# A change to a kernel

A Trainium2 kernel in Tile. Each change is traced through the code before it is run; then its result is given, and at the end why.

## The inputs

From the reference program:

~~~python
kernel_name = 'mk_prb_d1_jaxref_r4_6372e9'
_drawn_inputs = setup_inputs
def setup_inputs(seed: int=0):
    np.random.seed(seed)
    _w = jnp.asarray
    def _L0_attn_setup():
        import jax, jax.numpy as jnp
        import numpy as np
        EMBED_DIM = 256
        NUM_HEADS = 16
        HEAD_DIM = EMBED_DIM // NUM_HEADS
        NUM_FEATS = 64
        YAT_EPS = 0.1
        BATCH = 4
        SEQ = 1024
        def _spherical_features(x, projection):
            x_norm = x / (jnp.linalg.norm(x, axis=-1, keepdims=True) + 1e-08)
            proj = jnp.einsum('bhsd,hfd->bhsf', x_norm, projection)
            return jax.nn.relu(proj) + YAT_EPS
        key = jax.random.key(seed)
        ks = jax.random.split(key, 6)
        s = 1.0 / np.sqrt(EMBED_DIM)
        return {'x': jax.random.normal(ks[0], (BATCH, SEQ, EMBED_DIM), jnp.float32), 'Wq': jax.random.normal(ks[1], (EMBED_DIM, EMBED_DIM), jnp.float32) * s, 'bq': jnp.zeros((EMBED_DIM,), jnp.float32), 'Wk': jax.random.normal(ks[2], (EMBED_DIM, EMBED_DIM), jnp.float32) * s, 'bk': jnp.zeros((EMBED_DIM,), jnp.float32), 'Wv': jax.random.normal(ks[3], (EMBED_DIM, EMBED_DIM), jnp.float32) * s, 'bv': jnp.zeros((EMBED_DIM,), jnp.float32), 'Wo': jax.random.normal(ks[4], (EMBED_DIM, EMBED_DIM), jnp.float32) * s, 'bo': jnp.zeros((EMBED_DIM,), jnp.float32), 'projection': jax.random.normal(ks[5], (NUM_HEADS, NUM_FEATS, HEAD_DIM), jnp.float32)}
    _L0_attn_in = _L0_attn_setup()
    def _L0_ffn_setup():
        import jax, jax.numpy as jnp
        import numpy as np
        NUM_EXPERTS = 8
        TOP_K = 2
        CAP_RATIO = 1.25
        INIT_STD = 0.02
        key = jax.random.key(seed)
        k1, k2, k3, k4 = jax.random.split(key, 4)
        B, T, H, F = (4, 512, 256, 1024)
        x = jax.random.normal(k1, (B, T, H), jnp.float32)
        router_w = jax.random.normal(k2, (NUM_EXPERTS, H), jnp.float32) * INIT_STD
        w1 = jax.random.normal(k3, (NUM_EXPERTS, H, F), jnp.float32) * INIT_STD
        w2 = jax.random.normal(k4, (NUM_EXPERTS, F, H), jnp.float32) * INIT_STD
        return {'x': x, 'router_w': router_w, 'w1': w1, 'w2': w2}
    _L0_ffn_in = _L0_ffn_setup()
    _d = {'L0_attn_x': _L0_attn_in['x'], 'L0_attn_Wq': _L0_attn_in['Wq'], 'L0_attn_bq': _L0_attn_in['bq'], 'L0_attn_Wk': _L0_attn_in['Wk'], 'L0_attn_bk': _L0_attn_in['bk'], 'L0_attn_Wv': _L0_attn_in['Wv'], 'L0_attn_bv': _L0_attn_in['bv'], 'L0_attn_Wo': _L0_attn_in['Wo'], 'L0_attn_bo': _L0_attn_in['bo'], 'L0_attn_projection': _L0_attn_in['projection'], 'L0_ffn_router_w': _L0_ffn_in['router_w'], 'L0_ffn_w1': _L0_ffn_in['w1'], 'L0_ffn_w2': _L0_ffn_in['w2']}
    _x0 = _d['L0_attn_x']
    _d['L0_attn_x'] = jax.random.normal(jax.random.fold_in(jax.random.key(seed), 1), (8, 1024, 256), dtype=_x0.dtype)
    del _x0
    return _d
def setup_inputs(seed=0):
    import zlib
    import numpy as np
    out = dict(_drawn_inputs(seed))
    spreads = {'L0_attn_bq': (0.0, 0.8),
     'L0_attn_bk': (0.0, 0.8),
     'L0_attn_bv': (0.0, 0.1),
     'L0_attn_bo': (0.0, 0.1)}
    factors = {'L0_attn_Wq': 5.889, 'L0_attn_Wk': 5.289, 'L0_attn_Wv': 2.89, 'L0_attn_projection': 8.0}
    for name, (base, spread) in spreads.items():
        noise = np.random.default_rng([zlib.crc32(name.encode()), seed]).standard_normal(out[name].shape)
        drawn = base * np.exp(spread * noise) if base else spread * noise
        out[name] = jnp.asarray(drawn.astype(out[name].dtype))
    for name, factor in factors.items():
        out[name] = (out[name] * factor).astype(out[name].dtype)
    return out
~~~

## The kernel

This version passes the check below.

~~~python
from contextlib import ExitStack
import concourse.bass as bass
import concourse.tile as tile
from concourse.ap import dram_disjoint_views
from concourse import mybir
from concourse.engine_type import EngineType
from concourse.masks import make_identity
from concourse._compat import with_exitstack
F32 = mybir.dt.float32
F32R = mybir.dt.float32r
BF16 = mybir.dt.bfloat16
I32 = mybir.dt.int32
AF = mybir.ActivationFunctionType
ALU = mybir.AluOpType
AX = mybir.AxisListType
P = 128
B, S, D = 8, 1024, 256
NTOK = B * S
H, HD, NF = 16, 16, 64
E, FF = 8, 1024
CAP = int(1.25 * NTOK * 2 / E) + 1
TPE = -(-CAP // P)
SLOTS = TPE * P
TPH = 4
HB = NTOK // (TPH * P)
QKV_N = 3 * D + E
RT = 8
DUMP = 4 * P
NV1 = 9
NKP = 3
KACT = True
QDVE = False
NFC = FF // P
T1 = 16
DLY = (0.5, 1.5, 0.5)
OB = 1
SKEW = 2
SYNC = mybir.DependencyInfo(mybir.DependencyClass.Sync, mybir.DependencyReason.DATA)
@with_exitstack
def kernel_body(
    ctx: ExitStack,
    tc: tile.TileContext,
    x: bass.AP,
    xT: bass.AP,
    wf: bass.AP,
    bqk: bass.AP,
    bv: bass.AP,
    Wo: bass.AP,
    bo: bass.AP,
    proj: bass.AP,
    w1: bass.AP,
    w2: bass.AP,
    out: bass.AP,
):
    nc = tc.nc
    dram = ctx.enter_context(tc.tile_pool(name="dram", bufs=1, space=bass.MemoryType.DRAM))
    xn_d = dram.tile([NTOK + DUMP, D], F32, name="xn_d")
    tbl = dram.tile([E * SLOTS, 2], I32, name="tbl")
    const = ctx.enter_context(tc.tile_pool(name="const", bufs=1))
    ident = const.tile([P, P], F32, name="ident")
    make_identity(nc, ident)
    cnt_f = const.tile([P, E], F32, name="cnt_f")
    nc.vector.memset(cnt_f, 0.0)
    def split(dst_hi, dst_lo, src, neg=False, hi_eng=None):
        sc = -1.0 if neg else 1.0
        nc.scalar.mul(dst_hi, src, sc)
        if neg:
            nc.vector.scalar_tensor_tensor(
                dst_lo, src, -1.0, dst_hi.bitcast(F32), ALU.mult, ALU.subtract
            )
        else:
            nc.vector.tensor_tensor(dst_lo, src, dst_hi.bitcast(F32), ALU.subtract)
    psA = ctx.enter_context(tc.tile_pool(name="psA", bufs=2, space=bass.MemoryType.PSUM))
    psB = ctx.enter_context(tc.tile_pool(name="psB", bufs=5, space=bass.MemoryType.PSUM))
    psC = ctx.enter_context(tc.tile_pool(name="psC", bufs=1, space=bass.MemoryType.PSUM))
    nc.scalar.preload_act_table_set("natural_log_exp_and_others")
    tblv = dram_disjoint_views(tbl, 2 * RT)
    outv = dram_disjoint_views(out, 4)
    cstack = ctx.enter_context(ExitStack())
    astack = ctx.enter_context(ExitStack())
    cc = cstack.enter_context(tc.tile_pool(name="cc", bufs=1))
    keep = cstack.enter_context(tc.tile_pool(name="keep", bufs=6))
    ac = astack.enter_context(tc.tile_pool(name="ac", bufs=1, side="right"))
    wk = astack.enter_context(tc.tile_pool(name="wk", bufs=2, side="right"))
    def rsqrt(dst, v, n, tag):
        l = wk.tile([P, n], F32, tag=tag + "l", name="rs_l")
        nc.scalar.activation(l, v, AF.Ln)
        r = wk.tile([P, n], F32, tag=tag + "r", name="rs_r")
        nc.scalar.activation(r, l, AF.Exp, scale=-0.5)
        t = wk.tile([P, n], F32, tag=tag + "t", name="rs_t")
        nc.vector.tensor_tensor(t, r, r, ALU.mult)
        nc.vector.scalar_tensor_tensor(t, t, -0.5, v, ALU.mult, ALU.mult)
        nc.vector.scalar_tensor_tensor(dst, t, 1.5, r, ALU.add, ALU.mult)
    lns = {}
    def tiles(ap, hb):
        return ap[hb * TPH * P : (hb + 1) * TPH * P, :].rearrange("(t p) d -> p t d", p=P)
    def stage_l(hb):
        xt = wk.tile([P, TPH, D], F32, tag="xt", name="xt", bufs=3)
        nc.sync.dma_start(xt, tiles(x, hb))
        st = wk.tile([P, TPH, 6], F32, tag="st", name="st")
        mv = wk.tile([P, TPH, 2], F32, tag="mv", name="mv")
        for t in range(TPH):
            nc.vector.bn_stats(st[:, t, :], xt[:, t, :])
            nc.vector.bn_aggr(mv[:, t, :], st[:, t, :])
        ve = wk.tile([P, TPH], F32, tag="ve", name="ve")
        nc.vector.tensor_scalar(ve, mv[:, :, 1], 1e-5, None, ALU.add)
        rstd = keep.tile([P, TPH], F32, tag="rstd", name="rstd")
        rsqrt(rstd, ve, TPH, "ln")
        nmr = keep.tile([P, TPH], F32, tag="nmean", name="nmean")
        nc.vector.scalar_tensor_tensor(nmr, mv[:, :, 0], -1.0, rstd, ALU.mult, ALU.mult)
        lns[hb] = rstd, nmr
        yield 0.5
        for t in range(TPH):
            nc.scalar.activation(
                xt[:, t, :], xt[:, t, :], AF.Identity, bias=nmr[:, t : t + 1], scale=rstd[:, t : t + 1]
            )
        nc.sync.dma_start(tiles(xn_d, hb), xt)
        yield 0.5
    whi = ac.tile([P, 2, QKV_N], F32R, name="whi")
    wlo = ac.tile([P, 2, QKV_N], F32R, name="wlo")
    bbc = ac.tile([P, 2 * D], F32, name="bbc")
    ufull = ac.tile([P, P], BF16, name="ufull")
    ustr = ac.tile([P, P], BF16, name="ustr")
    wexp = ac.tile([P, RT, E], F32, name="wexp")
    v1s = [ac.tile([P, H, 32], F32, name=f"v1_{i}") for i in range(NV1)]
    kps = [ac.tile([P, H, NF + 1], F32, name=f"kp_{i}") for i in range(NKP)]
    wohi = cc.tile([P, 2, D], F32R, name="wohi")
    wolo = cc.tile([P, 2, D], F32R, name="wolo")
    bobc = cc.tile([P, D], F32, name="bobc")
    phi = cc.tile([P, 4, D], F32R, name="phi")
    plo = cc.tile([P, 4, D], F32R, name="plo")
    c01 = cc.tile([P, 1], F32, name="c01")
    nums = [cc.tile([P, 8, 32], F32, name=f"num_{i}") for i in range(2)]
    dens = [cc.tile([P, 8, 32], F32, name=f"den_{i}") for i in range(2)]
    qts = {}
    kvp = {}
    nds = {}
    lgs = {}
    ents = {}
    qks = {}
    def rows(hb, tp):
        xw = wk.tile([P, 2, 2 * P], F32, tag="xw", name="xw", bufs=2)
        xhi = wk.tile([P, 2, 2 * P], F32R, tag="xhi", name="xhi", bufs=3)
        xlo = wk.tile([P, 2, 2 * P], F32R, tag="xlo", name="xlo", bufs=2)
        r0 = (hb * TPH + 2 * tp) * P
        nc.sync.dma_start(xw, xT[:, r0 : r0 + 2 * P].rearrange("(k p) n -> p k n", p=P))
        split(xhi, xlo, xw)
        xts[hb, tp] = xhi, xlo
    xts = {}
    def stage_a(hb):
        if hb == 0:
            rows(0, 0)
        b, hh = divmod(hb, 2)
        rstd = lns[hb][0]
        qk = wk.tile([P, TPH, 2 * D], F32, tag="qk", name="qk", bufs=3)
        if hh == 0:
            lgs[b] = wk.tile([P, RT, E], F32, tag="lg", name="lg")
        lg = lgs[b]
        ss = wk.tile([P, TPH, 2 * H], F32, tag="ss", name="ss")
        for tp in range(TPH // 2):
            xhi, xlo = xts.pop((hb, tp))
            for i in range(2):
                if i == 1 and tp == 0:
                    rows(hb, 1)
                    yield 0.4
                if i == 0 and tp == 1 and hb + 1 < HB:
                    rows(hb + 1, 0)
                    yield 0.4
                t = 2 * tp + i
                pqk = psB.tile([P, 512], F32, tag="mm", name="pqk")
                pv = psB.tile([P, 512], F32, tag="mm", name="pv")
                n = 0
                for k in range(2):
                    for a, w in ((xhi, whi), (xhi, wlo), (xlo, whi)):
                        c = slice(i * P, (i + 1) * P)
                        nc.tensor.matmul(pqk, a[:, k, c], w[:, k, 0:512], start=n == 0, stop=n == 5)
                        nc.tensor.matmul(pv[:, : D + E], a[:, k, c], w[:, k, 512:], start=n == 0, stop=n == 5)
                        n += 1
                    yield 1.0
                r = rstd[:, t : t + 1]
                nc.vector.scalar_tensor_tensor(qk[:, t, :], pqk, r, bbc, ALU.mult, ALU.add)
                v1 = v1s[(hb * TPH + t) % NV1]
                nc.scalar.mul(v1[:, :, 0:HD], pv[:, :D].rearrange("p (h d) -> p h d", d=HD), r)
                nc.scalar.mul(lg[:, hh * TPH + t, :], pv[:, D : D + E], r)
                sq = wk.tile([P, 512], F32, tag="sq", name="sq")
                nc.scalar.activation(sq, qk[:, t, :], AF.Square)
                nc.vector.tensor_reduce(
                    ss[:, t, :], sq.rearrange("p (h d) -> p h d", d=HD), axis=AX.X, op=ALU.add
                )
        sv = ss.rearrange("p t h -> p (t h)")
        nc.vector.tensor_scalar(sv, sv, 1e-30, None, ALU.max)
        rs = wk.tile([P, TPH * 2 * H], F32, tag="rs", name="rs")
        rsqrt(rs, sv, TPH * 2 * H, "nm")
        rn = wk.tile([P, TPH, 2 * H], F32, tag="rn", name="rn")
        nv = rn.rearrange("p t h -> p (t h)")
        nc.scalar.activation(nv, rs, AF.Ln, scale=1e-8, bias=1.0)
        nc.scalar.activation(nv, nv, AF.Exp, scale=-1.0)
        nc.gpsimd.tensor_tensor(nv, nv, rs, ALU.mult)
        for g in (slice(H, 2 * H), slice(0, H)):
            for t in range(TPH):
                q3 = qk[:, t, :].rearrange("p (h d) -> p h d", d=HD)[:, g, :]
                nc.gpsimd.tensor_tensor(q3, q3, rn[:, t, g].unsqueeze(2).to_broadcast([P, H, HD]), ALU.mult)
        qks[hb] = qk
    with tc.tile_pool(name="ini", bufs=1) as ini:
        wst = ini.tile([P, 2, QKV_N], F32, name="wst")
        for k in range(2):
            nc.sync.dma_start(wst[:, k, :], wf[k * P : (k + 1) * P, :])
        one = ini.tile([P, P], F32, name="one")
        nc.vector.memset(one, 1.0 / D)
        rows(0, 0)
        l0 = stage_l(0)
        next(l0)
        for v1 in v1s:
            nc.gpsimd.memset(v1, 0.0)
            nc.gpsimd.memset(v1[:, :, 16:17], 1.0)
        for kp in kps:
            nc.gpsimd.memset(kp[:, :, NF : NF + 1], 1.0)
        for c in (slice(0, 512), slice(512, QKV_N)):
            n = c.stop - c.start
            pm = psB.tile([P, 512], F32, tag="mm", name="pm")
            for k in range(2):
                nc.tensor.matmul(pm[:, :n], one, wst[:, k, c], start=k == 0, stop=k == 1)
            for k in range(2):
                nc.vector.tensor_tensor(wst[:, k, c], wst[:, k, c], pm[:, :n], ALU.subtract)
                split(whi[:, k, c], wlo[:, k, c], wst[:, k, c])
        nc.sync.dma_start(bbc, bqk.partition_broadcast(P))
        for _ in l0:
            pass
        for _ in stage_l(1):
            pass
        for _ in stage_a(0):
            pass
        prs = ini.tile([P, 4, D], F32, name="prs")
        nc.sync.dma_start(prs, proj)
        split(phi, plo, prs)
        wost = ini.tile([P, 2, D], F32, name="wost")
        nc.sync.dma_start(wost, Wo.rearrange("(k p) n -> p k n", p=P))
        nc.sync.dma_start(bobc, bo.partition_broadcast(P))
        bvc = ini.tile([P, 2], F32, name="bvc")
        nc.sync.dma_start(bvc, bv.rearrange("(k p) -> p k", p=P), allow_slow_non_contiguous=True)
        nc.vector.memset(c01, 0.1)
        for i in range(2):
            nc.gpsimd.memset(nums[i], 0.0)
            nc.gpsimd.memset(dens[i], 0.0)
        nc.vector.memset(ufull, 1.0)
        nc.gpsimd.memset(ustr, 0.0)
        nc.gpsimd.affine_select(
            ustr, ustr, pattern=[[-1, P]], compare_op=ALU.is_ge, fill=1.0, base=0, channel_multiplier=1
        )
        wexp_i = ini.tile([P, RT, E], I32, name="wexp_i")
        nc.gpsimd.iota(wexp_i, pattern=[[0, RT], [-1, E]], base=E, channel_multiplier=0)
        nc.vector.tensor_copy(wexp, wexp_i)
        tinit = ini.tile([P, E, TPE, 2], I32, name="tinit")
        nc.gpsimd.memset(tinit, 0)
        for t in range(TPE):
            nc.gpsimd.iota(
                tinit[:, :, t, 0], pattern=[[0, E]], base=NTOK + t % 4 * P, channel_multiplier=1
            )
        nc.sync.dma_start(tbl.rearrange("(e p t) c -> p e t c", e=E, p=P), tinit)
        zrow = ini.tile([P, 4, D], F32, name="zrow")
        nc.gpsimd.memset(zrow, 0.0)
        for a in (xn_d, out):
            nc.sync.dma_start(a[NTOK : NTOK + DUMP, :].rearrange("(t p) d -> p t d", p=P), zrow)
        split(wohi, wolo, wost, neg=True)
        bvf = ini.tile([P, 2, P], F32, name="bvf")
        nc.vector.tensor_copy(bvf, bvc.unsqueeze(2).to_broadcast([P, 2, P]))
        pbv = psB.tile([P, 512], F32, tag="mm", name="pbv")
        for k in range(2):
            nc.tensor.matmul(pbv[:, :D], bvf[:, k, :], wost[:, k, :], start=k == 0, stop=k == 1)
        nc.vector.tensor_tensor(bobc, bobc, pbv[:, :D], ALU.add)
    wc = cstack.enter_context(tc.tile_pool(name="wc", bufs=2, reuse_waits="tile"))
    def stage_r(b):
        lg = lgs.pop(b)
        tok0 = b * RT * P
        N3 = [P, RT, E]
        def w3(name):
            return wk.tile(N3, F32, tag="r_" + name, name="r_" + name)
        def w2t(name):
            return wk.tile([P, RT], F32, tag="r_" + name, name="r_" + name)
        def bc(a):
            return a.unsqueeze(2).to_broadcast(N3)
        def pick(l, m, name):
            nc.vector.tensor_reduce(m, l, axis=AX.X, op=ALU.max)
            s = w3("s" + name)
            nc.vector.tensor_tensor(s, l, bc(m), ALU.is_equal)
            nc.vector.tensor_tensor(s, s, wexp, ALU.mult)
            iw = w2t("iw" + name)
            nc.vector.tensor_reduce(iw, s, axis=AX.X, op=ALU.max)
            oh = w3("oh" + name)
            nc.vector.tensor_tensor(oh, s, bc(iw), ALU.is_equal)
            return iw, oh
        m1, m2 = w2t("m1"), w2t("m2")
        iw1, oh1 = pick(lg, m1, "1")
        yield 1
        l2 = w3("l2")
        nc.vector.scalar_tensor_tensor(l2, oh1, -3.0e38, lg, ALU.mult, ALU.add)
        iw2, oh2 = pick(l2, m2, "2")
        yield 1
        ex = w3("ex")
        nc.vector.tensor_tensor(ex, lg, bc(m1), ALU.subtract)
        nc.scalar.activation(ex, ex, AF.Exp)
        se = w2t("se")
        nc.vector.tensor_reduce(se, ex, axis=AX.X, op=ALU.add)
        nc.vector.reciprocal(se, se)
        nc.vector.tensor_tensor(ex, ex, bc(se), ALU.mult)
        pr = wk.tile([P, 2, RT], F32, tag="r_pr", name="r_pr")
        tmp = w3("tmp")
        for i, oh in enumerate((oh1, oh2)):
            nc.vector.tensor_tensor(tmp, ex, oh, ALU.mult)
            nc.vector.tensor_reduce(pr[:, i, :], tmp, axis=AX.X, op=ALU.add)
        dn = w2t("dn")
        nc.vector.tensor_tensor(dn, pr[:, 0, :], pr[:, 1, :], ALU.add)
        nc.vector.reciprocal(dn, dn)
        ent = wk.tile([P, RT, 2, 2], I32, tag="r_ent", name="r_ent")
        nc.gpsimd.iota(ent[:, :, :, 0], pattern=[[P, RT], [0, 2]], base=tok0, channel_multiplier=1)
        for i in range(2):
            nc.vector.tensor_tensor(ent[:, :, i, 1].bitcast(F32), pr[:, i, :], dn, ALU.mult)
        yield 1
        am = wk.tile(N3, BF16, tag="r_am", name="r_am")
        nc.vector.tensor_tensor(am, oh1, oh2, ALU.add)
        pp = psA.tile([P, 512], F32, tag="tr", name="pp")
        W = (RT + 1) * E
        nc.tensor.matmul(pp[:, : RT * E], ustr, am.rearrange("p t e -> p (t e)"), start=True, stop=False, skip_group_check=True)
        for t in range(RT):
            n = RT - t
            nc.tensor.matmul(
                pp[:, (t + 1) * E : W].rearrange("p (n e) -> p n e", e=E),
                ufull,
                am[:, t : t + 1, :].to_broadcast([P, n, E]),
                start=False,
                stop=t == RT - 1,
                skip_group_check=True,
            )
        yield 1
        rk = w3("rk")
        nc.vector.tensor_tensor(
            rk,
            pp[:, : RT * E].rearrange("p (t e) -> p t e", e=E),
            cnt_f.unsqueeze(1).to_broadcast(N3),
            ALU.add,
        )
        nc.vector.tensor_tensor(cnt_f, cnt_f, pp[:, RT * E : W], ALU.add)
        rr = wk.tile([P, 2, RT], F32, tag="r_rr", name="r_rr")
        for i, oh in enumerate((oh1, oh2)):
            nc.vector.tensor_tensor(tmp, rk, oh, ALU.mult)
            nc.vector.tensor_reduce(rr[:, i, :], tmp, axis=AX.X, op=ALU.add)
        yield 1
        ri = wk.tile([P, 2, RT], I32, tag="r_ri", name="r_ri")
        nc.vector.tensor_copy(ri, rr)
        lo = wk.tile([P, 2, RT], I32, tag="r_lo", name="r_lo")
        nc.vector.tensor_scalar(lo, ri, P - 1, None, ALU.bitwise_and)
        nc.vector.tensor_scalar(ri, ri, 7, None, ALU.logical_shift_right)
        ad = wk.tile([P, 2, RT], F32, tag="r_ad", name="r_ad")
        nc.vector.scalar_tensor_tensor(ad, lo, float(TPE), ri, ALU.mult, ALU.add)
        for i, iw in enumerate((iw1, iw2)):
            nc.vector.scalar_tensor_tensor(ad[:, i, :], iw, -float(SLOTS), ad[:, i, :], ALU.mult, ALU.add)
        nc.vector.tensor_scalar(rr, rr, float(CAP), 65536.0, ALU.is_ge, ALU.mult)
        adr = wk.tile([P, 2, RT], I32, tag="r_adr", name="r_adr")
        nc.vector.scalar_tensor_tensor(adr, ad, float(E * SLOTS), rr, ALU.add, ALU.add)
        yield 1
        ents[b] = adr, ent
    def stage_t(b):
        adr, ent = ents.pop(b)
        for t in range(RT):
            for i in range(2):
                yield 0.5
                nc.gpsimd.indirect_dma_start(
                    tblv[2 * t + i][:, :],
                    bass.IndirectOffsetOnAxis(ap=adr[:, i, t : t + 1], axis=0),
                    ent[:, t, i, :],
                    None,
                    bounds_check=E * SLOTS - 1,
                    oob_is_err=False,
                )
                yield 0.5
    def stage_b(hb):
        b, hh = divmod(hb, 2)
        qk = qks.pop(hb)
        if hh == 0:
            kvp[b] = psC.tile([P, 4, NF + 1], F32, tag="kv", name="kv")
        kts = []
        qts[hb] = []
        def stacks(c):
            pt = psA.tile([P, TPH, P], F32, tag="tr", name="pqkt")
            for t in range(TPH):
                nc.tensor.transpose(pt[:, t, :], qk[:, t, c * P : (c + 1) * P], ident)
            for i in range(2):
                if c < 2:
                    s = wc.tile([P, TPH, P], F32R, tag="qt", name="qt", bufs=12)
                    qts[hb].append(s)
                else:
                    s = wk.tile([P, TPH, P], F32R, tag="kt", name="kt", bufs=5)
                    kts.append(s)
                hi, lo = slice(64 * i, 64 * i + 64), slice(64 - 64 * i, 128 - 64 * i)
                nc.scalar.copy(s[hi], pt[hi])
                nc.vector.tensor_tensor(s[lo], pt[hi], s[hi].bitcast(F32), ALU.subtract)
        def kv(t):
            v1 = v1s[(hb * TPH + t) % NV1]
            kp = kps[(hb * TPH + t) % NKP]
            tt = hh * TPH + t
            for g in range(4):
                for j in range(4):
                    h = 2 * (4 * (g // 2) + j) + g % 2
                    nc.tensor.matmul(
                        kvp[b][32 * j : 32 * j + 32, g, :],
                        v1[:, h, :],
                        kp[:, h, :],
                        start=tt == 0 and g == 0,
                        stop=tt == 7 and g == 3,
                        skip_group_check=True,
                    )
        stacks(2)
        yield 0.43
        stacks(3)
        yield 0.43 + DLY[2]
        for t in range(TPH):
            kp = kps[(hb * TPH + t) % NKP]
            for s2 in range(2):
                pf = psB.tile([P, 2, D], F32, tag="mm", name="pf")
                for i in range(2):
                    s = 2 * s2 + i
                    nc.tensor.matmul(pf[:, i, :], kts[s][:, t, :], phi[:, s, :], start=True, stop=False)
                    nc.tensor.matmul(pf[:, i, :], kts[s][:, t, :], plo[:, s, :], start=False, stop=True)
                dst = kp[:, 8 * s2 : 8 * s2 + 8, 0:NF]
                src = pf.rearrange("p i (h f) -> p (i h) f", f=NF)
                if s2 == 0 or KACT:
                    nc.scalar.activation(dst, src, AF.Relu)
                else:
                    nc.vector.tensor_scalar(dst, src, 0.0, None, ALU.max)
                yield 0.43
            if t > 0:
                kv(t - 1)
                yield 1.03
            if t in (0, 2):
                stacks(t // 2)
                yield 0.43
        kv(TPH - 1)
        if hh == 1:
            nds[b] = kv_done(b)
        yield 1.03
    def kv_done(b):
        num, den = nums[b % 2], dens[b % 2]
        kvc = wc.tile([P, 4], F32, tag="kvc", name="kvc")
        nc.vector.tensor_scalar(kvc, kvp[b][:, :, NF], 0.1, None, ALU.mult)
        kvs = wc.tile([P, 4, NF], F32, tag="kvs", name="kvs")
        nc.vector.tensor_tensor(kvs, kvp[b][:, :, 0:NF], kvc.unsqueeze(2).to_broadcast([P, 4, NF]), ALU.add)
        pt = psA.tile([P, 2, 4, 32], F32, tag="tr", name="ptk")
        for g in range(2):
            nc.tensor.transpose(
                pt[:, g].rearrange("p j m -> p (j m)"),
                kvs[:, 2 * g : 2 * g + 2, :].rearrange("p g f -> p (g f)"),
                ident,
            )
        for gg in range(2):
            r = slice(64 * gg, 64 * gg + 64)
            c = slice(16 * gg, 16 * gg + 16)
            for g in range(2):
                nc.vector.tensor_copy(num[r, 4 * g : 4 * g + 4, c], pt[r, g, :, 0:16])
                nc.vector.tensor_copy(
                    den[r, 4 * g : 4 * g + 4, c], pt[r, g, :, 16:17].to_broadcast([64, 4, 16])
                )
        return num, den
    def constants(b):
        num, den = nds[b]
        pc = psA.tile([P, 512], F32, tag="tr", name="pc")
        for p in range(8):
            j, c = p % 4, p // 4
            for i, m in enumerate((num, den)):
                nc.tensor.matmul(
                    pc[32 * j : 32 * j + 32, 2 * c + i : 2 * c + i + 1], m[:, p, :], c01, start=True, stop=True
                )
        cb = wc.tile([P, 4], F32, tag="cb", name="cb")
        nc.vector.tensor_copy(cb, pc[:, :4])
        nds[b] = num, den, cb
    def stage_c(hb):
        b, hh = divmod(hb, 2)
        num, den = nds[b][:2]
        xt = wc.tile([P, TPH, D], F32, tag="xs", name="xs")
        nc.sync.dma_start(xt, tiles(x, hb))
        rstd, nmr = lns.pop(hb)
        sc = wc.tile([P, TPH], F32, tag="sc", name="sc")
        nc.gpsimd.tensor_scalar(sc, rstd, 1.0, None, ALU.add)
        for t in range(TPH):
            nc.scalar.activation(
                xt[:, t, :], xt[:, t, :], AF.Identity, bias=nmr[:, t : t + 1], scale=sc[:, t : t + 1]
            )
        nc.gpsimd.tensor_tensor(xt, xt, bobc.unsqueeze(1).to_broadcast([P, TPH, D]), ALU.add)
        ohi = wc.tile([P, 2, 512], F32R, tag="ohi", name="ohi", bufs=1)
        olo = wc.tile([P, 2, 512], F32R, tag="olo", name="olo", bufs=1)
        for c in range(2):
            qps = []
            for j in range(4):
                p = 4 * c + j
                pf = psB.tile([P, 512], F32, tag="mm", name="pfq")
                s, q = divmod(p, 2)
                rhs = qts[hb][s].rearrange("p t n -> p (t n)")
                nc.tensor.matmul(pf, phi[:, s, q * P : (q + 1) * P], rhs, start=True, stop=False)
                nc.tensor.matmul(pf, plo[:, s, q * P : (q + 1) * P], rhs, start=False, stop=True)
                qp = wc.tile([P, 512], F32, tag="qp", name="qp", bufs=6)
                if j == 3 and QDVE:
                    nc.vector.tensor_scalar(qp, pf, 0.0, None, ALU.max)
                else:
                    nc.scalar.activation(qp, pf, AF.Relu)
                qps.append(qp)
                yield 0.43
                if hh == 0 and c == 0 and j == 1:
                    constants(b)
            if c == 0:
                cb = nds[b][2]
            yield DLY[0]
            pn = psB.tile([P, 512], F32, tag="mm", name="pn")
            pd = psB.tile([P, 512], F32, tag="mm", name="pd")
            for pso, m in ((pd, den), (pn, num)):
                for j in range(4):
                    nc.tensor.matmul(
                        pso[32 * j : 32 * j + 32, :], m[:, 4 * c + j, :], qps[j], start=True, stop=True
                    )
                yield 1.02
            dbias = cb[:, 2 * c + 1 : 2 * c + 2]
            rd = wc.tile([P, 512], F32, tag="rd", name="rd")
            nc.scalar.activation(rd, pd, AF.Ln, bias=dbias)
            nc.scalar.activation(rd, rd, AF.Exp, scale=-1.0)
            dd = wc.tile([P, 512], F32, tag="dd", name="dd")
            nc.vector.scalar_tensor_tensor(dd, pd, dbias, rd, ALU.add, ALU.mult)
            nc.vector.scalar_tensor_tensor(dd, dd, -2.0, rd, ALU.add, ALU.mult)
            nc.vector.scalar_tensor_tensor(dd, pn, cb[:, 2 * c : 2 * c + 1], dd, ALU.add, ALU.mult)
            split(ohi[:, c, :], olo[:, c, :], dd)
        qts.pop(hb)
        yield DLY[1]
        for tp in range(2):
            po = psB.tile([P, 2, D], F32, tag="mm", name="po")
            for i in range(2):
                t = 2 * tp + i
                n = 0
                for c in range(2):
                    for a, w in ((ohi, wohi), (ohi, wolo), (olo, wohi)):
                        nc.tensor.matmul(
                            po[:, i, :], a[:, c, t * P : (t + 1) * P], w[:, c, :], start=n == 0, stop=n == 5
                        )
                        n += 1
            ot = wc.tile([P, 2, D], F32, tag="ot", name="ot")
            nc.vector.tensor_tensor(ot, po, xt[:, 2 * tp : 2 * tp + 2, :], ALU.add)
            r0 = (hb * TPH + 2 * tp) * P
            nc.sync.dma_start(out[r0 : r0 + 2 * P, :].rearrange("(t p) d -> p t d", p=P), ot)
            yield 1.3
    COST = {"l": 1, "r": 6.1, "t": 16, "a": 8.8, "b": 9.4 + DLY[2], "c": 10.1 + DLY[0] * 2 + DLY[1]}
    def interleave(gens):
        live = [[0.0, COST[k], g] for k, g in gens]
        while live:
            live.sort(key=lambda z: z[0] / z[1])
            z = live[0]
            try:
                z[0] += next(z[2]) + 1e-3
            except StopIteration:
                live.pop(0)
    for i in range(-1, HB):
        gens = []
        if 2 <= i + 3 < HB:
            gens.append(("l", stage_l(i + 3)))
        if 0 <= i - 2:
            gens.append(("c", stage_c(i - 2)))
        if 0 <= i < HB:
            gens.append(("b", stage_b(i)))
        if 0 <= i + 2 < HB:
            gens.append(("a", stage_a(i + 2)))
        if 0 <= i and i % 2 == 0 and i < HB:
            gens.append(("r", stage_r(i // 2)))
        if i % 2 == 1 and i > 0:
            gens.append(("t", stage_t(i // 2)))
        interleave(gens)
    astack.close()
    def attention_end():
        for i in (HB - 2, HB - 1):
            for _ in stage_c(i):
                pass
        cstack.close()
    moe(ctx, tc, ident, xn_d, tbl, cnt_f, w1, w2, out, outv, split, psA, psB, psC, attention_end)
def moe(ctx, tc, ident, xn_d, tbl, cnt_f, w1, w2, out, outv, split, ps1, ps2, pstr, attention_end):
    nc = tc.nc
    mw = ctx.enter_context(tc.tile_pool(name="mw", bufs=2, side="right", reuse_waits="tile"))
    mk = ctx.enter_context(tc.tile_pool(name="mk", bufs=2, side="right", reuse_waits="tile"))
    m2 = []
    def load_weights(e):
        w1h = mw.tile([P, 2, FF], F32R, tag="w1h", name="w1h")
        w1l = mw.tile([P, 2, FF], F32R, tag="w1l", name="w1l")
        w2h = mw.tile([P, NFC, D], F32R, tag="w2h", name="w2h")
        w2l = mw.tile([P, NFC, D], F32R, tag="w2l", name="w2l")
        sl = mk.tile([P, TPE, 2], I32, tag="sl", name="sl", bufs=3)
        nc.sync.dma_start(sl, tbl[e * SLOTS : (e + 1) * SLOTS, :].rearrange("(p t) c -> p t c", p=P))
        def part(i):
            k, j = i % 4 // 2, i % 2
            st = mw.tile([P, 512], F32, tag="wst", name="wst", bufs=3)
            if i < 4:
                c = slice(512 * j, 512 * j + 512)
                nc.sync.dma_start(st, w1[e, k * P : (k + 1) * P, c])
                split(w1h[:, k, c], w1l[:, k, c], st)
            else:
                q = 2 * (2 * k + j)
                s3 = st.rearrange("p (c n) -> p c n", n=D)
                nc.sync.dma_start(s3, w2[e, q * P : (q + 2) * P, :].rearrange("(c p) n -> p c n", p=P))
                split(w2h[:, q : q + 2, :], w2l[:, q : q + 2, :], s3)
        return (w1h, w1l, w2h, w2l, sl), part
    def gather(sl, t0, nt):
        xg = mk.tile([P, 4, D], F32, tag="xg", name="xg", bufs=3)
        for t in range(nt):
            nc.gpsimd.indirect_dma_start(
                xg[:, t, :], None, xn_d[:, :], bass.IndirectOffsetOnAxis(ap=sl[:, t0 + t, 0:1], axis=0)
            )
        return xg
    def to_rows(xg, nt, k, x2=None):
        N = nt * P
        if x2 is None:
            xh = mk.tile([P, 2, 512], F32R, tag="xh", name="xh")
            xl = mk.tile([P, 2, 512], F32R, tag="xl", name="xl")
            x2 = xh, xl
        pt = pstr.tile([P, 512], F32, tag="kv", name="pt")
        for t in range(nt):
            nc.tensor.transpose(pt[:, t * P : (t + 1) * P], xg[:, t, k * P : (k + 1) * P], ident)
        split(x2[0][:, k, :N], x2[1][:, k, :N], pt[:, :N])
        return x2
    def layer1(wts, x2, N, f):
        w1h, w1l = wts[0], wts[1]
        xh, xl = x2
        ph = ps1.tile([P, 512], F32, tag="tr", name="ph")
        n = 0
        for k in range(2):
            for w, a in ((w1h, xh), (w1l, xh), (w1h, xl)):
                nc.tensor.matmul(ph[:, :N], w[:, k, f * P : (f + 1) * P], a[:, k, :N], start=n == 0, stop=n == 5)
                n += 1
        return ph
    def act(ph, N, tag="", bufs=4):
        h = mk.tile([P, 512], F32, tag="h", name="h", bufs=3)
        nc.scalar.activation(h[:, :N], ph[:, :N], AF.Silu)
        hh = (m2[0] if tag else mk).tile([P, 512], F32R, tag="hh" + tag, name="hh", bufs=bufs)
        hl = (m2[0] if tag else mk).tile([P, 512], F32R, tag="hl" + tag, name="hl", bufs=bufs)
        nc.vector.tensor_copy(hh[:, :N], h[:, :N])
        nc.vector.tensor_tensor(hl[:, :N], h[:, :N], hh[:, :N].bitcast(F32), ALU.subtract)
        return hh, hl
    def layer2(wts, py, h2, nt, f):
        w2h, w2l = wts[2], wts[3]
        hh, hl = h2
        for t in range(nt):
            c = slice(t * P, (t + 1) * P)
            o = py[t // 2][:, t % 2, :]
            first = f == 0 and t % 2 == 0
            last = f == NFC - 1 and (t % 2 == 1 or t == nt - 1)
            nc.tensor.matmul(o, hh[:, c], w2h[:, f, :], start=first, stop=False, skip_group_check=True)
            nc.tensor.matmul(o, hh[:, c], w2l[:, f, :], start=False, stop=False, skip_group_check=True)
            nc.tensor.matmul(o, hl[:, c], w2h[:, f, :], start=False, stop=last, skip_group_check=True)
    group = []
    def combine(sl, py, t0, nt, views=True):
        yo = m2[0].tile([P, 4, D], F32, tag="yo", name="yo")
        for t in range(nt):
            nc.vector.tensor_scalar(
                yo[:, t, :], py[t // 2][:, t % 2, :], sl[:, t0 + t, 1:2].bitcast(F32), None, ALU.mult
            )
        new = []
        for t in range(nt):
            ins = nc.gpsimd.indirect_dma_start(
                (outv[t] if views else out)[:, :],
                bass.IndirectOffsetOnAxis(ap=sl[:, t0 + t, 0:1], axis=0),
                yo[:, t, :],
                None,
                compute_op=ALU.add,
            )
            for old in group if views else ():
                tc.add_manual_dep(ins.ins, old.ins.name, SYNC, reason="rows of another expert")
            new.append(ins)
        group[:] = new
    def new_py(nt):
        return [ps2.tile([P, 2, D], F32, tag="mm", name="py") for i in range((nt + 1) // 2)]
    def weights_now(e):
        w, part = load_weights(e)
        for i in range(8):
            part(i)
        return w
    def over_rows(e):
        xg = gather(W[e][4], T1, 2)
        pt = pstr.tile([P, 2, 2 * P], F32, tag="kv", name="pto")
        for k in range(2):
            for t in range(2):
                nc.tensor.transpose(pt[:, k, t * P : (t + 1) * P], xg[:, t, k * P : (k + 1) * P], ident)
        xh = m2[0].tile([P, 2, 2 * P], F32R, tag="xoh", name="xoh", bufs=1)
        xl = m2[0].tile([P, 2, 2 * P], F32R, tag="xol", name="xol", bufs=1)
        split(xh, xl, pt)
        return xh, xl
    def over1(e, x2, i):
        xh, xl = x2
        w1h, w1l = W[e][0], W[e][1]
        phs = [ps1.tile([P, 2, 2 * P], F32, tag="tr", name="pho") for _ in range(OB)]
        for arm in tc.Switch({EngineType.PE: any_over[e]}, n=2):
            if arm == 0:
                for ph in phs:
                    nc.tensor.matmul(ph.rearrange("p j n -> p (j n)"), zb[:, :P], zb, start=True, stop=True)
            else:
                for b in range(OB):
                    for j in range(2):
                        f = 2 * (OB * i + b) + j
                        n = 0
                        for k in range(2):
                            for w, a in ((w1h, xh), (w1l, xh), (w1h, xl)):
                                nc.tensor.matmul(
                                    phs[b][:, j, :],
                                    w[:, k, f * P : (f + 1) * P],
                                    a[:, k, :],
                                    start=n == 0,
                                    stop=n == 5,
                                )
                                n += 1
        return [act(ph.rearrange("p j n -> p (j n)"), 512, "o", 4) for ph in phs]
    def over2(e, h2s):
        w2h, w2l = W[e][2], W[e][3]
        py = ps2.tile([P, 2, D], F32, tag="mm", name="pyo")
        for arm in tc.Switch({EngineType.PE: n_over[e]}, n=3):
            if arm < 2:
                nc.tensor.matmul(
                    py.rearrange("p t d -> p (t d)"), zb[:, :P], zb, start=True, stop=arm == 0, skip_group_check=True
                )
            for f in range(NFC if arm else 0):
                hh, hl = h2s[f // 2]
                for t in range(arm):
                    c = slice((f % 2 * 2 + t) * P, (f % 2 * 2 + t + 1) * P)
                    for n, (a, w) in enumerate(((hh, w2h), (hh, w2l), (hl, w2h))):
                        nc.tensor.matmul(
                            py[:, t, :],
                            a[:, c],
                            w[:, f, :],
                            start=arm == 2 and f == 0 and t == 0 and n == 0,
                            stop=f == NFC - 1 and t == arm - 1 and n == 2,
                            skip_group_check=True,
                        )
        combine(W[e][4], [py], T1, 2)
    W = {0: weights_now(0)}
    blocks = [(e, t0) for e in range(E) for t0 in range(0, T1, 4)]
    XG, X = {}, {}
    def prefetch(n):
        if n < len(blocks):
            e, t0 = blocks[n]
            XG[n] = gather(W[e][4], t0, 4)
    prefetch(0)
    prefetch(1)
    attention_end()
    m2.append(ctx.enter_context(tc.tile_pool(name="mk2", bufs=2, reuse_waits="tile")))
    X[0] = to_rows(XG[0], 4, 0)
    to_rows(XG[0], 4, 1, X[0])
    cnt_i = mk.tile([1, 2 * E + 1], I32, name="cnt_i", bufs=1)
    over = mk.tile([1, 3, E], F32, name="over", bufs=1)
    for i, lim in enumerate((T1 * P, (T1 + 1) * P)):
        nc.vector.tensor_scalar(over[:, i, :], cnt_f[0:1, :], float(lim), None, ALU.is_gt)
    nc.vector.tensor_tensor(over[:, 1, :], over[:, 0, :], over[:, 1, :], ALU.add)
    nc.vector.tensor_reduce(over[:, 2, 0:1], cnt_f[0:1, :], axis=AX.X, op=ALU.max)
    nc.vector.tensor_copy(cnt_i, over.rearrange("p a e -> p (a e)")[:, : 2 * E + 1])
    zb = mk.tile([P, 512], BF16, name="zb", bufs=1)
    nc.vector.memset(zb, 0.0)
    any_over, n_over = [], []
    for e in range(E):
        any_over.append(nc.tensor.value_load(cnt_i[0:1, e : e + 1], min_val=0, max_val=1))
        n_over.append(nc.tensor.value_load(cnt_i[0:1, E + e : E + e + 1], min_val=0, max_val=2))
    hs, pys = {}, {}
    def finish(v):
        n, f = divmod(v, NFC)
        e, t0 = blocks[n]
        if f == 0:
            pys[n] = new_py(4)
        layer2(W[e], pys[n], hs.pop(v), 4, f)
        if f == NFC - 1:
            combine(W[e][4], pys.pop(n), t0, 4)
    ho, xo = {}, {}
    for n, (e, t0) in enumerate(blocks):
        first, last = t0 == 0, t0 == T1 - 4
        if first and e + 1 < E:
            W[e + 1], part = load_weights(e + 1)
            todo = [(part, i) for i in range(8)]
        for f in range(NFC):
            u = n * NFC + f
            if f == 1:
                prefetch(n + 2)
            if last and f == 2:
                xo[e] = over_rows(e)
            if n + 1 < len(blocks):
                if f == 3:
                    X[n + 1] = to_rows(XG[n + 1], 4, 0)
                if f == 5:
                    to_rows(XG[n + 1], 4, 1, X[n + 1])
            if f % 2 == 0 and todo:
                p, i = todo.pop(0)
                p(i)
            hs[u] = act(layer1(W[e], X[n], 4 * P, f), 4 * P)
            if u >= SKEW:
                finish(u - SKEW)
            if first and e > 0 and f < 4 // OB:
                ho.setdefault(e - 1, []).extend(over1(e - 1, xo[e - 1], f))
            if first and e > 0 and f == 4 // OB + 1:
                over2(e - 1, ho.pop(e - 1))
    n = len(blocks) * NFC
    for v in range(n - SKEW, n):
        finish(v)
    for i in range(4 // OB):
        ho.setdefault(E - 1, []).extend(over1(E - 1, xo[E - 1], i))
    over2(E - 1, ho.pop(E - 1))
    most = nc.values_load(cnt_i[0:1, 2 * E : 2 * E + 1], min_val=0, max_val=NTOK)
    with tc.If(most > (T1 + 2) * P):
        nt = TPE - T1 - 2
        for e in range(E):
            w = weights_now(e)
            xg = gather(w[4], T1 + 2, nt)
            x2 = to_rows(xg, nt, 0)
            to_rows(xg, nt, 1, x2)
            py = new_py(nt)
            for f in range(NFC):
                layer2(w, py, act(layer1(w, x2, nt * P, f), nt * P), nt, f)
            combine(w[4], py, T1 + 2, nt, views=False)
def _layout(i):
    import numpy as _np
    x = _np.asarray(i["L0_attn_x"]).reshape(NTOK, D)
    pt = _np.asarray(i["L0_attn_projection"]).transpose(0, 2, 1)
    proj = _np.zeros((2, 4, HD, 4, 4, NF), pt.dtype)
    for h in range(H):
        proj[:, h % 4, :, h // 4, h % 4, :] = pt[h]
    return {
        "x": x,
        "xT": x.T,
        "wf": _np.concatenate(
            [_np.asarray(i["L0_attn_" + n]) for n in ("Wq", "Wk", "Wv")] + [_np.asarray(i["L0_ffn_router_w"]).T], axis=1
        ),
        "bqk": _np.concatenate([_np.asarray(i["L0_attn_bq"]), _np.asarray(i["L0_attn_bk"])]),
        "bv": i["L0_attn_bv"],
        "Wo": i["L0_attn_Wo"],
        "bo": i["L0_attn_bo"],
        "proj": proj.reshape(P, 4, D),
        "w1": i["L0_ffn_w1"],
        "w2": i["L0_ffn_w2"],
    }
_OUTS = [((NTOK + DUMP, D), "float32")]
def kernel(**inputs):
    import numpy as _np
    import concourse.bacc as _bacc
    import concourse.tile as _tile
    from concourse import mybir as _mybir
    from concourse.bass_utils import run_bass_kernel_spmd as _run
    nc = _bacc.Bacc("TRN2", target_bir_lowering=False, num_devices=1)
    arrays, args = {}, []
    for name, a in _layout(inputs).items():
        a = _np.ascontiguousarray(a)
        arrays[f"in_{name}_dram"] = a
        args.append(nc.dram_tensor(f"in_{name}_dram", a.shape, _mybir.dt.from_np(a.dtype), kind="ExternalInput").ap())
    for i, (shape, dtype) in enumerate(_OUTS):
        dt = _mybir.dt.from_np(_np.dtype(dtype))
        args.append(nc.dram_tensor(f"out_{i}_dram", shape, dt, kind="ExternalOutput").ap())
    with _tile.TileContext(nc) as tc:
        kernel_body(tc, *args)
    r = _run(nc, [arrays], core_ids=[0])
    return r.results[0]["out_0_dram"][:NTOK].reshape(B, S, D)
~~~

## The check

Each version is built for the chip and then run in the instruction-level simulator with its race detector on. The run must end, and the outputs must be finite and agree with the reference within bounds. A version can fail by a data race, a semaphore race, a deadlock, NaN or inf, wrong values, a read of memory that it has not written, or a refusal by the build. The simulator fills memory that was never written with NaN and refuses most reads of bytes that still belong to an earlier tile. Tile gives a tile its slot at its first write; tiles of one tag take their slots in the order in which the code first writes them, while other ready work may be reordered; a deadlock over slots is found when the kernel is built.

## Change 1, to the kernel above

~~~diff
--- before.py
+++ after.py
@@ -35,6 +35,7 @@
 DLY = (0.5, 1.5, 0.5)
 OB = 1
 SKEW = 2
+END = (5,10)
 SYNC = mybir.DependencyInfo(mybir.DependencyClass.Sync, mybir.DependencyReason.DATA)
 @with_exitstack
 def kernel_body(
@@ -569,10 +570,13 @@
             gens.append(("t", stage_t(i // 2)))
         interleave(gens)
     astack.close()
-    def attention_end():
-        for i in (HB - 2, HB - 1):
-            for _ in stage_c(i):
-                pass
+    def delayed(by, gen):
+        yield by
+        yield from gen
+    def attention_end(gen):
+        COST["d"] = COST["c"] + END[0]
+        COST["m"] = END[1] + 6
+        interleave([("c", stage_c(HB - 2)), ("d", delayed(END[0], stage_c(HB - 1))), ("m", delayed(END[1], gen))])
         cstack.close()
     moe(ctx, tc, ident, xn_d, tbl, cnt_f, w1, w2, out, outv, split, psA, psB, psC, attention_end)
 def moe(ctx, tc, ident, xn_d, tbl, cnt_f, w1, w2, out, outv, split, ps1, ps2, pstr, attention_end):
@@ -739,10 +743,16 @@
             XG[n] = gather(W[e][4], t0, 4)
     prefetch(0)
     prefetch(1)
-    attention_end()
+    def begin():
+        for k in range(2):
+            X[0] = to_rows(XG[0], 4, k, X.get(0))
+            yield 1
+        for f in range(2):
+            PH[f] = layer1(W[0], X[0], 4 * P, f)
+            yield 2
+    PH = {}
+    attention_end(begin())
     m2.append(ctx.enter_context(tc.tile_pool(name="mk2", bufs=2, reuse_waits="tile")))
-    X[0] = to_rows(XG[0], 4, 0)
-    to_rows(XG[0], 4, 1, X[0])
     cnt_i = mk.tile([1, 2 * E + 1], I32, name="cnt_i", bufs=1)
     over = mk.tile([1, 3, E], F32, name="over", bufs=1)
     for i, lim in enumerate((T1 * P, (T1 + 1) * P)):
@@ -785,7 +795,7 @@
             if f % 2 == 0 and todo:
                 p, i = todo.pop(0)
                 p(i)
-            hs[u] = act(layer1(W[e], X[n], 4 * P, f), 4 * P)
+            hs[u] = act(PH.pop(u) if u in PH else layer1(W[e], X[n], 4 * P, f), 4 * P)
             if u >= SKEW:
                 finish(u - SKEW)
             if first and e > 0 and f < 4 // OB:
~~~

### Trace

1. Hunks in order.
   - `END = (5,10)`: a constant of generator delays.
   - `attention_end(gen)`: replaces two sequential `stage_c` runs (hb 14, then 15) with an interleave of three generators, c, d and m. Touches psB tag "mm" (5 banks), wc tags "qp" (6), "ohi"/"olo" (1 each), "rd", "dd", "ot", "xs" (2 each), and psA "tr" through `constants`.
   - `begin()`: moves `to_rows` for block 0 (psC "kv") and two `layer1` calls (psA "tr", 2 banks) in among them.
   - `PH.pop(u)`: the main loop consumes those two PSUM tiles.

2. Names. `PH = {}` is bound after `def begin` but before `begin()` is advanced. `X.get(0)` is None at k=0, so xh and xl are created; at k=1 the pair is passed back. `COST` is a dict of the enclosing function, so the writes to "d" and "m" are legal. `delayed` yields its number first and then the generator. The names hold.

3. Does the main loop meet the right tiles? u=0 and u=1 pop `PH[0]` and `PH[1]`, both with N=512, e=0 and f=0,1, which are the same arguments as before. Between their creation and their use, no other "tr" tile is first written: `constants(7)` runs early in c (S2), and stage 15 has hh=1, so it makes none. Two tiles fit two banks, and `act` at u=0 reads one before u=2 needs a slot. Closed by `PH.pop(u) if u in PH`.

4. Segments of `stage_c` and their yields, plus 0.001 each: S0–S3 (c=0, j=0..3) 0.43 each; S4 0.5; S5 (pd) 1.02; S6 (pn) 1.02; S7 (dd and split of c=0, then j=0 of c=1) 0.43; S8–S10 0.43; S11 0.5; S12 (pd) 1.02; S13 (pn) 1.02; S14 (dd and split of c=1) 1.5; S15 (`po`, tp=0) 1.3; S16 (`po`, tp=1) 1.3. Cumulative value before S7 is 4.267, before S12 6.492, before S15 10.035, before S16 11.336.

5. Costs. c is 10.1 + 1.0 + 1.5 = 12.6, d is 17.6, m is 16. d begins at 5.001 and m at 10.001. The smallest z[0]/z[1] is advanced next.
   - c before S6 .258, S7 .339, S8 .373, S9 .407, S10 .441, S11 .475, S12 .515, S13 .596, S14 .677, S15 .796, S16 .900.
   - d before S0 .284, S1 .309, S2 .333, S3 .358, S4 .382, S5 .411, S6 .469, S7 .527, S8 .551, S9 .576, S10 .600, S11 .625, S12 .653, S13 .711, S14 .769, S15 .854, S16 .928.
   - m: rows .625 and .688, layer1 .750 and .875.
   The tail of the code order is therefore: d S14, c S15, d S15, m f=1, c S16, d S16.

6. Can "qp" with 6 slots lock? The first four (c, c=0) are read by c S5 and S6, which precede everything of d. Then come d's three, c's one, d's fourth and c's second: six live. c's third (S9) needs one of d's, freed by d S5 and S6. In "mm" the tiles then held are c's pf of S9, d's pd, c's pf of S10 and d's pn: four, within five. So d's pn can be written, and its matmuls free d's four qp slots.

7. The next round of "qp": c's four, then d's S7 and S8 make six, and d S9 waits for c's pn at S13. Held in "mm" are c's pd, d's pf of S9 and c's pn, with d's earlier pd/pn freed once `dd` of d S7 is computed. That computation needs a "dd" slot: c's first dd has been split already, so one is free. No cycle here.

8. Can "dd" lock? d's dd of S7 is held until its `split(ohi[:, c, :], ...)` has run. c's second dd takes the other slot and is split into c's own ohi, already placed. d's second dd then follows in that slot. So "dd" makes no cycle of its own, but it leaves the question of when d's split may write.

9. "ohi" and "olo" have `bufs=1`. c's ohi is first written at c S7 and last read by the `po` matmuls of c S16 (`a[:, c, t * P : (t + 1) * P]` with t = 2, 3). d's ohi is first written at d S7 by `nc.scalar.mul(dst_hi, src, sc)`. Calling `wc.tile` early gives no slot; the first write does. That write must wait for every reader of c's ohi, c S16 among them. Other ready work may pass it, so this alone is only a stall.

10. Does c S16 depend on anything of d? Its output is `po = psB.tile(..., tag="mm")`. The code order of first writes in "mm" at the tail is: c `po` tp=0, d `po` tp=0, c `po` tp=1, d `po` tp=1. Tiles of one tag are first written in that order, however many of the five banks are free. So c's tp=1 `po` waits for the first write of d's tp=0 `po`.

11. The first write of d's tp=0 `po` is a matmul whose stationary operand is d's `ohi[:, 0, 0:128]`.
    d po(0) → d ohi written → c ohi released → c po(1) → d po(0).
    "olo" closes the same cycle through the `(olo, wohi)` matmuls.

12. Is the order of d S15 before c S16 fragile? 15.036 / 17.6 = 0.8543 against 11.336 / 12.6 = 0.8997. The margin is wide, and generation is deterministic. In the code before the change, hb 15 started only after hb 14 had written both of its `po` tiles, and the main loop never runs two `stage_c` together, so one ohi slot sufficed.

13. Remaining places. "xs" has two slots for two stages, which fits. "rd" tiles are read out by dd without needing ohi. psC "kv": `kvp[7]` is finished by `kv_done(7)` before the block-0 transposes. `qts` of both hb were already held together before. None of these adds a fault.

14. Weighing. The cycle in step 11 holds on every schedule that keeps the first-write order of tag "mm", and no data access precedes it as a fault, since it is found when slots are assigned. What `reuse_waits="tile"` does is not printed; nothing shown lets it add a second slot to a `bufs=1` tag. The forecast is a slot deadlock found at the build.

Verdict before the run: it deadlocks (chance of passing: 8 in 100).

### Result

The version deadlocked.

~~~text
DeadlockException: Deadlock detected!
Tile sl_10722 (needed by I-10723, InstDMACopy from kernel.py::593) is waiting for a slot of tag 'sl' (without tag= or offset=, a tile's tag is its name) of pool 'mk' (bufs=3); all of that tag's slots are held by sl_8002, sl_8516, sl_9507.
Tile ohi_8131 (needed by I-8205, InstActivation from kernel.py::67) is waiting for a slot of tag 'ohi' (without tag= or offset=, a tile's tag is its name) of pool 'wc' (bufs=1); all of that tag's slots are held by ohi_8071.
Tile hh_8625 (needed by I-8627, InstTensorCopy from kernel.py::640) is waiting for a slot of tag 'hh' (without tag= or offset=, a tile's tag is its name) of pool 'mk' (bufs=4); all of that tag's slots are held by hh_8524, hh_8543, hh_8560, hh_8596.
Tile w1h_9503 (needed by I-9511, InstActivation from kernel.py::67) is waiting for a slot of tag 'w1h' (without tag= or offset=, a tile's tag is its name) of pool 'mw' (bufs=2); all of that tag's slots are held by w1h_7998, w1h_8512.
Tile wst_9888 (needed by I-9889, InstDMACopy from kernel.py::599) is waiting for a slot of tag 'wst' (without tag= or offset=, a tile's tag is its name) of pool 'mw' (bufs=3); all of that tag's slots are held by wst_9509, wst_9635, wst_9742.
Tile h_8709 (needed by I-8710, InstActivation from kernel.py::637) is waiting for a slot of tag 'h' (without tag= or offset=, a tile's tag is its name) of pool 'mk' (bufs=3); all of that tag's slots are held by h_8623, h_8655, h_8684.
Tile ph_8769 (needed by I-8770, InstMatmult from kernel.py::632) is waiting for a slot of tag 'tr' of pool 'psA' (bufs=2); all of that tag's slots are held by ph_8702, ph_8731.
Tile pt_9157 (needed by I-9158, InstMatmult from kernel.py::622) is waiting for a slot of tag 'kv' of pool 'psC' (bufs=1); all of that tag's slots are held by pt_9100.
[cut]
~~~

## Trying a fix

Step 11 found this fault. `ohi_8131`, first written at `nc.scalar.mul` in `split`, waits for the single slot held by `ohi_8071`; the other listed waits are likely downstream. `END[0]` of 5 sets the fatal `po` order, so a larger delay must put d S15 after c S16.

~~~diff
--- before.py
+++ after.py
@@ -36,5 +36,5 @@
 OB = 1
 SKEW = 2
-END = (5,10)
+END = (16, 10)
 SYNC = mybir.DependencyInfo(mybir.DependencyClass.Sync, mybir.DependencyReason.DATA)
 @with_exitstack
~~~

The value of d before S15 becomes 26.036 / 28.6 = 0.910, after c S16 at 0.900, so both c `po` tiles precede d's. The three generators still overlap. Six "qp" slots suffice: d S2 waits only for c S13, which needs no d result. "dd" and "mm" close no cycle, and no SBUF is added, whereas second `ohi` and `olo` slots need 8192 bytes per partition where about 2200 remain. The narrow margin of 0.011 and a hidden fault remain risks. Chance of passing: 88 in 100.

The patched version passed the check.

The pass confirms that the larger delay, which puts both `po` writes of c before those of d, removes the deadlock with `ohi` and `olo` still at one slot each; the patched version was not run on a chip. The patch cures the fault. It gives up overlap: d S0 now follows c S12, at 0.559 against 0.515. Second slots for `ohi` and `olo` are another place to mend; the 2200 bytes said to remain are a hand total that no run tested.

## Why change 1 failed

Tiles of one tag are first written in code order, whichever banks are free. A stage may therefore not hold the last slot of a tag while the reader that would release it waits in another tag's order behind a tile whose first write needs that slot. The rule on first writes comes from the stated check, the cycle from the code. Before the change the two stages ran in sequence, which protected both tags.

On a chip. The build stops while the instructions are being ordered, so no program exists and nothing reaches a chip.

The trace in hindsight. Steps 9 to 11 decided it, and step 12 supplied the margin; these hold on a recount. The first result settles that the build finds a deadlock with `ohi` held, and that `reuse_waits="tile"` adds no second slot, which step 14 left open from an option whose meaning is not printed. The printed part of the message does not show the "mm" edge, but the patched version supports it: only the delay changed, both tags kept one slot, and the build no longer deadlocked. The delay moves every segment of d, so the pass does not isolate that edge; the edge itself comes from the code and the rule on first writes. That pass also agrees with steps 6 and 7 in finding no lock over "qp", though in another interleaving.

To carry over. When two instances of a stage that ran in sequence are interleaved, list each tag with fewer slots than the two instances together hold across their yields (here the `bufs=1` tags and "qp"), and check whether the first-write order of a shared tag makes the earlier instance's last read wait for the later instance's first use.
